# A change to a kernel

A Trainium2 kernel in raw Bass. Each change is traced through the code before it is run; then its result is given, and at the end why.

## The inputs

From the reference program:

~~~python
kernel_name = 'mk_early_fusion_embed_d1_tok_img1024_r4_e29e15'
~~~

The reference program's inputs, by name, type and shape:

~~~text
x: float32 [32, 3, 96, 96]
x_txt: int32 [32, 77]
L0_tok_W: float32 [256, 768]
L0_tok_b: float32 [256]
L0_tok_cls_token: float32 [1, 1, 256]
L0_tok_pos_enc: float32 [1, 37, 256]
L0_txt_tok_emb: float32 [50257, 256]
L0_txt_pos_emb: float32 [5000, 256]
L0_txt_W_in: float32 [4, 1024, 256]
L0_txt_conv_w: float32 [4, 512, 1, 4]
L0_txt_conv_b: float32 [4, 512]
L0_txt_W_B: float32 [4, 64, 512]
L0_txt_W_C: float32 [4, 512, 64]
L0_txt_D_vec: float32 [4, 512]
L0_txt_W_out: float32 [4, 256, 512]
L0_txt_ln_g: float32 [4, 256]
L0_txt_ln_b: float32 [4, 256]
L0_attn_wqk: float32 [256, 128]
L0_attn_bqk: float32 [128]
L0_attn_gamma: float32 [2, 128]
L0_attn_beta: float32 [2, 128]
L0_attn_wv: float32 [256, 256]
L0_attn_bv: float32 [256]
L0_attn_rel_bias: float32 [32]
L0_ffn_w_router: float32 [8, 256]
L0_ffn_w_gate: float32 [8, 512, 256]
L0_ffn_w_up: float32 [8, 512, 256]
L0_ffn_w_down: float32 [8, 256, 512]
L0_ffn_ln_gamma: float32 [256]
L0_ffn_ln_beta: float32 [256]
~~~

## The kernel

This version passes the check below. Parts that the changes do not touch are left out, as marked.

~~~python
from contextlib import ExitStack
import concourse.bass as bass
from concourse import mybir
F32 = mybir.dt.float32
F32R = mybir.dt.float32r
I32 = mybir.dt.int32
U32 = mybir.dt.uint32
ACT = mybir.ActivationFunctionType
ALU = mybir.AluOpType
AX = mybir.AxisListType.X
P = 128
BATCH, TXT, PATCHES = 32, 77, 36
SEQ = 1 + PATCHES + TXT
D = 256
DC = D // P
IN_CH = 768
INNER, STATE, LAYERS = 512, 64, 4
FC = INNER // P
GB = 4
GROUPS = BATCH // GB
STEPS = LAYERS * GROUPS
KEEP = STEPS - GROUPS
GT = GB * TXT
TILE_ROWS = (104, 104, 100)
TILE_AT = (0, 104, 208)
TR = TILE_ROWS[0]
NT = len(TILE_ROWS)
# ... lines 28 to 33 left out
GS = GB * SEQ
EXPERTS, FFN = 8, 512
# ... lines 36 to 44 left out
BIAS_CUT = SEQ // 3
COUNT_STEPS = -(-TOKENS // P)
EPS = 1e-5
DECAY, INP = 0.95, 0.05
# ... lines 49 to 73 left out
        self.eng, self.sem, self.base, self.n, self.per = eng, sem, iteration * per, 0, per
# ... lines 75 to 79 left out
    def wait(self, n):
        self.eng.wait_ge(self.sem, self.base + n)
    def done(self):
        assert self.n == self.per, self.n
def wait(eng, sem, value):
    if not (isinstance(value, int) and value <= 0):
        eng.wait_ge(sem, value)
def settled(eng, sem):
    eng.sem_inc(sem, 1)
# ... lines 89 to 92 left out
def live(step):
    return step is not None
# ... lines 95 to 104 left out
def build(nc, patches, patches_tail, tokens, tok_w, tok_b, cls, pos_enc, tok_emb, pos_emb, w_in, w_b, w_c, w_out,
          small, ln_gb, wqk, wv, bv, rel_bias, w_gate, w_up, w_down, ffn_gb, consts, out):
    ctx = ExitStack()
    with ctx:
        def sb(name, shape, dt=F32):
            return ctx.enter_context(nc.sbuf_tensor(name, shape, dt))
        def sem(name):
            return ctx.enter_context(nc.semaphore(name))
        seq = nc.dram_tensor("seq", (TOKENS, D), F32, kind="Internal").ap()
# ... lines 114 to 140 left out
        def part(arena, cols, shape=None, rows=P):
            v = arena[0:rows, at[0]:at[0] + cols]
            at[0] += cols
            assert at[0] <= arena.shape[1], (at[0], arena.shape)
            return v
        at = [0]
        arena_b = sb("arena_b", [P, 9856])
        at[0] = 0
        u, sg = [], []
        for k in range(2):
            u.append(part(arena_b, FC * GT).rearrange("p (c t) -> p c t", c=FC))
            sg.append(part(arena_b, FC * GT).rearrange("p (c t) -> p c t", c=FC))
        y_full = part(arena_b, FC * GT).rearrange("p (c t) -> p c t", c=FC)
        decay = part(arena_b, GT)
        n = part(arena_b, NT * D, rows=TR).rearrange("p (j d) -> p j d", j=NT)
        stats = part(arena_b, NT * 6, rows=TR).rearrange("p (j s) -> p j s", j=NT)
        mv = part(arena_b, NT * 2, rows=TR).rearrange("p (j s) -> p j s", j=NT)
# ... lines 158 to 183 stand in the diff
            w_hi, w_lo = [], []
            for k in range(2):
# ... lines 186 to 192 stand in the diff
        padbuf = sb("padbuf", [P, EXPERTS + SPARE, ROW])
        at[0] = 0
# ... lines 195 to 199 left out
        H2 = 2 * W_COLS
        h_flat = h_all[:, :, :].rearrange("p b d -> p (b d)")
        at[0] = 0
# ... lines 203 to 209 left out
        at[0] = 0
# ... lines 211 to 228 left out
        before = part(arena_b, GB * 8, rows=SEQ).rearrange("p (k e) -> p k e", k=GB)
# ... lines 230 to 234 left out
        at[0] = 0
# ... lines 236 to 245 left out
        at[0] = 0
# ... lines 247 to 252 left out
        at[0] = 0
# ... lines 254 to 259 left out
        bank = [ctx.enter_context(nc.psum_tensor(f"bank{k}", [P, 512], F32)) for k in range(8)]
        ld_cst = sem("ld_cst")
        ld_text = sem("ld_text")
        ld_text_rest = sem("ld_text_rest")
        ld_layer, split_hi, split_lo = sem("ld_layer"), sem("split_hi"), sem("split_lo")
        split_c_hi, split_c = sem("split_c_hi"), sem("split_c")
# ... lines 266 to 269 left out
        ld_late = sem("ld_late")
        ld_toks = sem("ld_toks")
# ... lines 272 to 278 stand in the diff
        pat_ready = sem("pat_ready")
        zeroed = sem("zeroed")
        bias_seq = sem("bias_seq")
        emb_ready = [sem(f"emb_ready{k}") for k in range(2)]
        ident_ready = sem("ident_ready")
        pe_x, act_acc, dve_conv, dve_tap = sem("pe_x"), sem("act_acc"), sem("dve_conv"), sem("dve_tap")
# ... lines 285 to 290 stand in the diff
        pool_ng, rows_kept = sem("pool_ng"), sem("rows_kept")
        dve_passed, pool_passed, sp_passed, act_passed = (
            sem("dve_passed"), sem("pool_passed"), sem("sp_passed"), sem("act_passed"))
# ... lines 294 to 316 left out
        seq_b = seq.rearrange("(b s) d -> b s d", s=SEQ)
        def conv_w(layer, c, tap):
            return SML(W_CONV + (layer * FC + c) * 4 + tap)
        def group_rows(tile, g):
            return tile[:, bass.ds(g * (NT * D), NT * D)].rearrange("p (j d) -> p j d", j=NT)
        ZEROED = 6
        pieces = []
        for j in range(NT):
            t = TILE_AT[j]
            while t < TILE_AT[j] + TILE_ROWS[j]:
                b, p = divmod(t, TXT)
                m = min(TXT - p, TILE_AT[j] + TILE_ROWS[j] - t)
# ... lines 329 to 335 stand in the diff
                             (wc_raw[0:STATE, :], w_c[:, layer]), (wc_raw[STATE:P, :], w_c[:, layer])):
                eng.dma_start(dst, src).then_inc(ld_layer, 16)
        SPLITS = GROUPS - 2
        SPLIT_COLS = W_COLS // SPLITS
        assert SPLIT_COLS * SPLITS == W_COLS
        def split_part(g):
            return bass.ds(g * SPLIT_COLS - 2 * SPLIT_COLS, SPLIT_COLS)
        def in_half(half, layer, d, cut):
            return half[layer % 2][:, d * 2 * INNER + cut.start:d * 2 * INNER + cut.stop]
        def out_half(half, layer, c):
            return half[layer % 2][:, WIN_COLS + c * D:WIN_COLS + (c + 1) * D]
        B_GATE, B_STATE = 2, 5
        x_bank = lambda c: bank[c % 2]
        wc_bank = lambda c: bank[3 + c % 2]
# ... lines 350 to 354 left out
        def _(sp):
# ... lines 356 to 360 left out
            def store_patches(i, k, seqs=PT_SEQS):
                sp.wait_ge(pat_ready, i + 1)
                for q in range(seqs):
                    sp.dma_start(seq_b[bass.ds(i * PT_SEQS + q, 1), 1:1 + PATCHES, :].rearrange("b s d -> (b s) d"),
                                 pat_out[k][q * PATCHES:(q + 1) * PATCHES, :]).then_inc(seq_stored[k], 16)
            with sp.Fori(0, PT_FULL // 2 - 1) as pair:
                for k in range(2):
                    i = pair * 2 + k
                    sp.wait_ge(pat_mm, i + 1)
                    sp.dma_start(pat[k][:, :, :], patches[bass.ds(i + 2, 1)].rearrange("a p c t -> (a p) c t"))\
# ... lines 371 to 374 left out
            store_patches(PT_FULL - 2, 0)
            store_patches(PT_FULL - 1, 1)
# ... lines 377 to 384 stand in the diff
                sp.wait_ge(split_lo, layer * SPLITS)
                sp.wait_ge(split_c, layer)
# ... lines 387 to 412 stand in the diff
            for dst, src in ((wg_s, w_gate), (wu_s, w_up), (wd_s, w_down)):
                sp.dma_start(dst, src).then_inc(ld_ffn, 16)
# ... lines 415 to 418 left out
            for e in range(EXPERTS):
                row = sp.value_load(padrow_i[0:1, e:e + 1], min_val=e * REGION, max_val=e * REGION + TOKENS)
                sp.dma_start(xrows[bass.ds(row, P), :], padbuf[:, e, :]).then_inc(pad_sent, 16)
# ... lines 422 to 426 left out
            def load_block(j, k):
                row = sp.value_load(row_i[0:1, bass.ds(j, 1)], min_val=0, max_val=XROWS - P)
                sp.dma_start(x_g[k], xrows[bass.ds(row, P), :]).then_inc(x_in[k], 16)
# ... lines 430 to 439 left out
            def final_step(g, k):
                if has(g):
                    wait(sp, y_summed, g - 1)
                    settled(sp, sp_passed)
                    sp.dma_start(y12[k], yrows[bass.ds(g * (2 * GS), 2 * GS)]
# ... lines 445 to 448 left out
        def _(act):
            act.dma_start(tokens_s[:, :], tokens).then_inc(ld_toks, 16)
            act.dma_start(tokb, tok_b.partition_broadcast(PT)).then_inc(ld_pos, 16)
            for q in range(PT_SEQS):
                act.dma_start(posb[q * PATCHES:(q + 1) * PATCHES, :], pos_enc[1:1 + PATCHES, :]).then_inc(ld_pos, 16)
            act.dma_start(cls_s, cls.partition_broadcast(BATCH)).then_inc(ld_pos, 16)
            act.dma_start(pos0, pos_enc[0].partition_broadcast(BATCH)).then_inc(ld_pos, 16)
# ... lines 456 to 463 stand in the diff
            act.dma_start(tab_s[:, :], rel_bias.partition_broadcast(SEQ)).then_inc(ld_attn, 16)
            act.dma_start(bv_s, bv.partition_broadcast(SEQ)).then_inc(ld_attn, 16)
            act.wait_ge(ld_cst, 32)
            for k in range(3):
                act.activation(ident_r[:, k * P:(k + 1) * P], ident, ACT.Copy, scale=(0.0, 1.0, 0.0)[k])\
                    .then_inc(ident_ready, 1)
            def xt_copy(t, g, layer, d):
                act.wait_ge(pe_t, t * 2 + (d + 1))
                wait(act, xt_split, t * 2 + (d - 1))
                hi = xt_hi[:, d, bass.ds(g * GT, GT)]
                if layer < 0:
                    act.activation(x_full[d], bank[7 - d][:, 0:GT], ACT.Copy)
                    act.activation(hi, bank[7 - d][:, 0:GT], ACT.Copy).then_inc(act_xt, 1)
                else:
# ... lines 478 to 488 stand in the diff
                act.activation(w_hi[layer % 2][:, part], w_raw[:, part], ACT.Copy).then_inc(split_hi, parts)
            for d in range(DC):
                xt_copy(0, 0, -1, d)
            with act.Fori(1, GROUPS // 2) as g:
                for d in range(DC):
# ... lines 494 to 499 stand in the diff
            def conv_start(s, c):
                act.wait_ge(pe_x, s * FC + c + 1)
                wait(act, dve_c, (s - 2) * FC + c + 1)
                act.activation(u[s % 2][:, c, :], x_bank(c)[:, 0:GT], ACT.Identity,
# ... lines 504 to 509 stand in the diff
                wait(act, dve_y, (s - 2) * FC + c + 1)
                act.activation(sg[s % 2][:, c, :], bank[B_GATE][:, 0:GT], ACT.Silu).then_inc(act_g, 1)
            def upper_half(s, c):
                act.wait_ge(dve_y, s * FC + c + 1)
                wait(act, pe_o, s)
                act.activation(y_hi[:, c, :], y_full[:, c, :], ACT.Copy).then_inc(act_y, 1)
            def upper_state(s):
# ... lines 517 to 526 stand in the diff
                    conv_silu(b, 3)
                if live(a):
                    gate_silu(a, 0)
# ... lines 530 to 563 left out
            def gate_values(g, half):
                act.wait_ge(a_vm, g * 2 + (half + 1))
                wait(act, a_om, g * 2 - 1 + half)
                act.activation(a_v[:, 2 * half:2 * half + 2, :],
                               bank[3][0:SEQ, :].rearrange("p (k d) -> p k d", k=2), ACT.Silu).then_inc(a_vs, 1)
            def attn_step(g, k):
                if has(g):
                    for d in range(DC):
                        act.wait_ge(a_tr, g * 2 + (d + 1))
                        wait(act, a_vm, g * 2)
                        act.activation(a_nt[:, d, :], bank[d][:, 0:GS], ACT.Copy).then_inc(a_trc, 1)
                if has(g - 2):
                    for d in range(DC):
                        act.wait_ge(m_tr, (g - 2) * 2 + (d + 1))
                        wait(act, m_lm, g - 2)
                        act.activation(m_t[:, d, :], bank[(6, 0)[d]][:, 0:GS], ACT.Copy).then_inc(m_trc, 1)
# ... lines 580 to 583 left out
                if has(g):
                    act.wait_ge(a_qkm, g + 1)
                    wait(act, a_qkd, g)
                    act.activation(a_qk, bank[2][:, 0:GS], ACT.Silu, bias=SML(W_QK)).then_inc(a_qks, 1)
# ... lines 588 to 592 left out
                if has(g - 2):
                    act.wait_ge(m_norm, g - 1)
                    act.activation(a_x[k][1][:, :, 0:D], a_x[k][0][:, :, 0:D], ACT.Copy).then_inc(m_row2, 1)
                if has(g):
                    gate_values(g, 0)
                if has(g - 2):
                    act.wait_ge(m_gap, g - 1)
                    act.activation(gap_tanh, gap, ACT.Tanh, scale=0.5).then_inc(m_wt, 1)
# ... lines 601 to 608 left out
            def gate(j):
                act.wait_ge(f_gm, j + 1)
                wait(act, f_hh, j)
                act.activation(f_sg, bank[0][:, :], ACT.Silu).then_inc(f_silu, 1)
            def back_half(j, k):
# ... lines 614 to 616 left out
                act.activation(f_y[k], bank[4 + k][:, 0:D], ACT.Copy, scale=row_wt[:, k:k + 1]).then_inc(f_yc, 1)
# ... lines 618 to 633 left out
            def final_step(g, k):
                if has(g - 2):
                    act.wait_ge(y_done, g - 1)
                    settled(act, act_passed)
                    act.dma_start(out[bass.ds(g * GB - 2 * GB, GB)].rearrange("b s d -> s b d"),
                                  h_all[:, bass.ds(g * GB - 2 * GB, GB), :]).then_inc(out_sent, 16)
                if has(g):
                    act.wait_ge(y_rstd, g + 1)
                    wait(act, y_done, g - 1)
                    for b in range(GB):
                        i = act.activation(y_n[k][:, b, :], y_sum[k][:, b, :], ACT.Identity, bias=y_rs[k][:, 3, b:b + 1],
                                           scale=y_rs[k][:, 0, b:b + 1])
# ... lines 646 to 648 left out
        def _(pool):
            pool.wait_ge(ld_toks, 16)
            for g in range(GROUPS):
                wait(pool, emb_ready[g % 2], g // 2 * (16 * NT))
# ... lines 653 to 666 left out
            def split_weights(layer, part, upto, parts=1):
                pool.wait_ge(split_hi, upto)
# ... lines 669 to 675 stand in the diff
                pool.tensor_scalar(rstd[:, 1, :], mv[:, :, 1], EPS, None, ALU.add).then_inc(pool_var, 1)
                pool.wait_ge(pool_var, s + 1)
                pool.tensor_tensor(rstd[:, 0, :], rstd[:, 1, :], minus_half[0:TR, 0:NT], ALU.pow).then_inc(pool_rstd, 1)
            def lower_half(s, c):
# ... lines 680 to 695 stand in the diff
                if live(t):
# ... lines 697 to 702 stand in the diff
                if turns:
                    lower_turned(t, 0)
                if live(o):
                    lower_half(o, 2)
                    lower_half(o, 3)
                if turns:
# ... lines 709 to 714 stand in the diff
            def rsqrt(mv_, rs, stats_sem, count, chain, rstd_sem):
                pool.wait_ge(stats_sem, count)
                settled(pool, pool_passed)
# ... lines 718 to 723 left out
            def attn_step(g, k):
                if isinstance(g, int) and g == 0:
                    pool.wait_ge(rows_kept, GROUPS)
# ... lines 727 to 754 left out
            def final_step(g, k):
                if has(g):
# ... lines 757 to 766 left out
                    pool.tensor_scalar(rs[:, 3, :], rs[:, 2, :], -1.0, None, ALU.mult).then_inc(y_rstd, 1)
# ... lines 768 to 774 left out
        def _(pe):
            def patch_tile(i, k, m, turn_):
                pe.wait_ge(ld_pat[k], turn_ * 16 + 16)
                wait(pe, pat_ready, i - 1)
                for c in range(IN_CH // P):
                    mm = pe.matmul(bank[k][0:m, 0:D], pat[k][:, c, 0:m], tokw_s[:, c, :], start=(c == 0),
                                   stop=(c == IN_CH // P - 1))
                mm.then_inc(pat_mm, 1)
            def turn_embedding(g):
                for d in range(DC):
                    pe.wait_ge(dve_n, g * NT + NT)
                    wait(pe, act_xt, g * 2 + (d - 1))
                    for j in range(NT):
                        m = TILE_ROWS[j]
                        mm = pe.transpose(bank[7 - d][:, TILE_AT[j]:TILE_AT[j] + m], n[0:m, j, d * P:(d + 1) * P],
                                          ident[0:m, 0:m])
                    mm.then_inc(pe_t, 1)
# ... lines 792 to 798 left out
            with pe.Fori(2, PT_FULL // 2) as pair:
                for k in range(2):
                    turn_embedding(pair * 2 + (k - 2))
                    patch_tile(pair * 2 + k, k, PT, pair)
# ... lines 803 to 809 stand in the diff
                pairs = [(w, x, d) for d in range(DC) for w, x in ((w_hi, xt_hi), (w_lo, xt_hi), (w_hi, xt_lo))]
                for k, (w, x, d) in enumerate(pairs):
                    mm = pe.matmul(out_, in_half(w, layer, d, slice(c * P, (c + 1) * P)), x[:, d, cols],
                                   start=(k == 0), stop=(k == len(pairs) - 1))
                return mm
            def input_chunk(s, c):
                wait(pe, dve_tap, s * FC + c - 1)
                in_product(s, c, x_bank(c)[:, 0:GT]).then_inc(pe_x, 1)
            def gate_chunk(s, c):
                wait(pe, act_g, s * FC + c)
                in_product(s, FC + c, bank[B_GATE][:, 0:GT]).then_inc(pe_g, 1)
            def state_in(s, t):
                if live(t) and t < KEEP:
# ... lines 823 to 841 stand in the diff
                for j in range(NT):
                    tile = bass.ds(s % GROUPS * GT + TILE_AT[j], TILE_ROWS[j])
                    for d in range(DC):
                        for half in (xt_hi, xt_lo):
                            pe.matmul(out_tile(j), half[:, d, tile], ident_r[:, (1 - d) * P:(1 - d) * P + D],
                                      start=(j != 1 and d == 0 and half is xt_hi), stop=False, skip_group_check=True)
            def out_product(s, y, w, c, j, stop=False):
                return pe.matmul(out_tile(j), y[:, c, TILE_AT[j]:TILE_AT[j] + TILE_ROWS[j]], out_half(w, s // GROUPS, c),
                                 start=False, stop=stop, skip_group_check=True)
# ... lines 851 to 856 left out
            def out_lower(s):
                for c in range(FC):
                    pe.wait_ge(pool_y, s * FC + c + 1)
                    for j in range(NT):
                        mm = out_product(s, y_lo, w_hi, c, j, stop=(c == FC - 1))
                mm.then_inc(pe_o, 1)
            def turn(t, d):
# ... lines 864 to 868 left out
                for j in range(NT):
                    m = TILE_ROWS[j]
                    mm = pe.transpose(bank[B_STATE][:, TILE_AT[j]:TILE_AT[j] + m], n[0:m, j, d * P:(d + 1) * P],
                                      ident[0:m, 0:m])
                mm.then_inc(pe_t, 1)
            def text_step(i, a, b, o, t):
# ... lines 875 to 893 left out
                if turns:
                    turn(t, 1)
# ... lines 896 to 903 stand in the diff
                if live(a):
                    input_chunk(a, 3)
# ... lines 906 to 912 left out
            def values(g, half):
                wait(pe, a_vs, g * 2 + half)
                for b in range(2 * half, 2 * half + 2):
# ... lines 916 to 918 left out
                    mm = pe.matmul(bank[3][0:SEQ, (b % 2) * D:(b % 2 + 1) * D], ones[0:1, :], bv_s[0:1, :], start=False,
                                   stop=True)
                mm.then_inc(a_vm, 1)
            def attended(g, half):
# ... lines 923 to 928 left out
                for b in range(2 * half, 2 * half + 2):
                    mm = pe.matmul(bank[(5, 2)[half]][0:SEQ, (b % 2) * D:(b % 2 + 1) * D], a_w[:, b * SEQ:(b + 1) * SEQ],
                                   a_v[:, b, :], start=True, stop=True)
                mm.then_inc(a_om, 1)
            def turn_routed(g, k, d):
# ... lines 934 to 936 left out
                for b in range(GB):
                    mm = pe.transpose(bank[(6, 0)[d]][:, b * SEQ:(b + 1) * SEQ], a_x[k][0][:, b, d * P:(d + 1) * P],
                                      ident[0:SEQ, 0:SEQ])
                mm.then_inc(m_tr, 1)
            def attn_step(g, k):
                if has(g - 1):
                    pe.wait_ge(a_qkd, g)
                    wait(pe, a_sa, g - 1)
                    for b in range(GB):
                        cut = slice(b * SEQ, (b + 1) * SEQ)
                        mm = pe.matmul(bank[4][0:SEQ, cut], a_k[:, cut], a_q[:, cut], start=True, stop=True)
                    mm.then_inc(a_sm, 1)
                if has(g):
                    pe.wait_ge(a_norm, g + 1)
                    for d in range(DC):
                        wait(pe, a_trc, g * 2 + (d - 1))
                        for b in range(GB):
                            mm = pe.transpose(bank[d][:, b * SEQ:(b + 1) * SEQ], a_n[:, b, d * P:(d + 1) * P],
                                              ident[0:SEQ, 0:SEQ])
                        mm.then_inc(a_tr, 1)
                if has(g):
                    pe.wait_ge(a_trc, g * 2 + 2)
                    wait(pe, a_h2, g * 2 - 2)
                    for d in range(DC):
                        mm = pe.matmul(bank[2][:, 0:GS], wqk_s[:, d, :], a_nt[:, d, :], start=(d == 0),
                                       stop=(d == DC - 1))
                    mm.then_inc(a_qkm, 1)
# ... lines 964 to 968 left out
                if has(g - 2):
                    pe.wait_ge(m_trc, (g - 2) * 2 + 2)
                    wait(pe, m_slot, g - 2)
                    for b in range(GB):
                        for d in range(DC):
                            at_ = W_R + d * EXPERTS
                            mm = pe.matmul(bank[7][0:SEQ, b * 8:(b + 1) * 8], m_t[:, d, b * SEQ:(b + 1) * SEQ],
                                           sml[:, at_:at_ + EXPERTS], start=(d == 0), stop=(d == DC - 1))
                    mm.then_inc(m_lm, 1)
# ... lines 978 to 993 left out
            def turn_block(j, k, turn_):
                pe.wait_ge(x_in[k], turn_ * 16 + 16)
                wait(pe, f_trc, j)
                for d in range(DC):
                    mm = pe.transpose(bank[2][:, d * P:(d + 1) * P], x_g[k][:, d * P:(d + 1) * P], ident)
                mm.then_inc(f_tr, 1)
            def gate_up(j, k):
                e = pe.value_load(expert_i[0:1, bass.ds(j, 1)], min_val=0, max_val=EXPERTS - 1)
                pe.wait_ge(f_trc, j + 1)
                for q, w, sig, free in ((0, wg_s, f_gm, f_silu), (1, wu_s, f_um, f_hh)):
                    wait(pe, free, j)
                    for d in range(DC):
                        mm = pe.matmul(bank[q][:, :], x_gt[k][:, d, :], w[:, d, bass.ds(e * FFN, FFN)], start=(d == 0),
                                       stop=(d == DC - 1))
                    mm.then_inc(sig, 1)
            def turn_hidden(j, k):
                pe.wait_ge(f_hh, j + 1)
                wait(pe, f_htc, j)
                for c in range(FC):
                    mm = pe.transpose(bank[3][:, c * P:(c + 1) * P], f_h[:, c * P:(c + 1) * P], ident)
                mm.then_inc(f_hm, 1)
            def down(j, k):
# ... lines 1016 to 1018 left out
                for c in range(FC):
                    mm = pe.matmul(bank[4 + k][:, 0:D], f_ht[k][:, c, :], wd_s[:, c, bass.ds(e * D, D)], start=(c == 0),
                                   stop=(c == FC - 1))
                mm.then_inc(f_dm, 1)
# ... lines 1023 to 1041 left out
        def _(dve):
# ... lines 1043 to 1046 left out
            def patch_tile(i, k, m, turn_):
                dve.wait_ge(pat_mm, i + 1)
                wait(dve, seq_stored[k], turn_ * (16 * PT_SEQS))
                dve.tensor_tensor(pat_out[k][0:m, :], bank[k][0:m, 0:D], posb[0:m, :], ALU.add).then_inc(pat_ready, 1)
            def embed(g, k, turn_):
                rows = group_rows(xtok, g)
                dve.wait_ge(emb_ready[k], turn_ * (16 * NT) + 16 * NT)
# ... lines 1054 to 1064 left out
            def bias_part(third):
                c = bias_chain
                cut = slice(third * BIAS_CUT, (third + 1) * BIAS_CUT)
# ... lines 1068 to 1072 left out
                else:
                    dve.wait_ge(ld_attn, 64)
                    dve.wait_ge(dve_n, GROUPS * NT)
# ... lines 1076 to 1088 left out
            dve.wait_ge(ld_txt_pos, 16 * PIECES)
# ... lines 1090 to 1094 left out
            with dve.Fori(2, PT_FULL // 2) as pair:
# ... lines 1096 to 1098 left out
                    split_input(pair * 2 + (k - 2))
            bias_part(0)
            patch_tile(PT_FULL - 1, 1, PT, PT_FULL // 2 - 1)
# ... lines 1102 to 1111 stand in the diff
                for tap in which:
                    if tap == 2:
# ... lines 1114 to 1117 left out
                    dve.scalar_tensor_tensor(acc[:, :, back_:TXT], x[:, :, 0:TXT - back_], conv_w(s // GROUPS, c, tap),
                                             acc[:, :, back_:TXT], ALU.mult, ALU.add)\
                        .then_inc(dve_conv if tap else dve_tap, 1)
            def skip(s, c):
                dve.wait_ge(pe_c, s * FC + c + 1)
                y1 = wc_bank(c)[:, 0:GT]
                dve.scalar_tensor_tensor(y1, u[s % 2][:, c, :], SML(W_D + s // GROUPS * FC + c), y1, ALU.mult, ALU.add)\
                    .then_inc(dve_c, 1)
            def gated(s, c):
# ... lines 1127 to 1129 left out
                dve.tensor_tensor(y_full[:, c, :], wc_bank(c)[:, 0:GT], sg[s % 2][:, c, :], ALU.mult).then_inc(dve_y, 1)
            def scan(s):
                dve.wait_ge(pe_b, s + 1)
# ... lines 1133 to 1140 stand in the diff
                for j in range(NT):
                    dve.bn_stats(stats[0:TILE_ROWS[j], j, :], out_tile(j)).then_inc(dve_bn, 1)
            def row_moments(s):
                wait(dve, pool_rstd, s)
                for j in range(NT):
                    m = TILE_ROWS[j]
                    dve.wait_ge(dve_bn, s * NT + j + 1)
                    last = dve.bn_aggr(mv[0:m, j, :], stats[0:m, j, :])
                last.then_inc(dve_stats, 1)
            def row_norm(t):
# ... lines 1151 to 1153 left out
                wait(dve, pool_ng, t - KEEP)
                for j in range(NT):
                    m = TILE_ROWS[j]
                    last = dve.tensor_scalar(n[0:m, j, :], out_tile(j), mv[0:m, j, 0:1], rstd[0:m, 0, j:j + 1],
                                             ALU.subtract, ALU.mult)
                last.then_inc(rows_n, 1)
            def text_step(i, a, b, o, t):
# ... lines 1161 to 1187 left out
                if live(a):
                    taps(a, 1, (1, 0))
# ... lines 1190 to 1195 stand in the diff
                if live(o):
                    row_stats(o)
# ... lines 1198 to 1203 left out
            rows_of = lambda g: h_all[:, bass.ds(g * GB, GB), :]
            def norm_stats(src, st, mv_, chain, stats_sem):
                for b in range(GB):
                    settled(dve, dve_passed)
# ... lines 1208 to 1227 left out
            def scale_scores(g):
# ... lines 1229 to 1231 left out
                dve.scalar_tensor_tensor(v3(a_arg), v3(bank[4][0:SEQ, 0:GS]), 1.0 / (SEQ * LAP_STD), wide(bias_t[:, :]),
                                         ALU.mult, ALU.add).then_inc(a_rec, 1)
# ... lines 1234 to 1238 left out
                dve.tensor_tensor(v3(a_rc), v3(a_rc), wide(causal), ALU.mult).then_inc(a_rec, 1)
            def weigh(g):
                dve.wait_ge(a_er, g + 1)
                dve.wait_ge(a_rec, g * 3 + 3)
                dve.tensor_tensor(a_w, a_w, a_rc, ALU.mult).then_inc(a_at, 1)
            def add_attended(g, half):
                dve.wait_ge(a_om, g * 2 + (half + 1))
# ... lines 1246 to 1260 left out
            def choose(g, chain):
# ... lines 1262 to 1272 left out
                dve.tensor_tensor(gap, top[:, :, 0], top[:, :, 1], ALU.subtract).then_inc(m_gap, 1)
# ... lines 1274 to 1289 left out
            def place_rows(g, k, chain):
# ... lines 1291 to 1295 left out
                for r in range(2):
                    v = chain.inc(dve.tensor_tensor(picked[r], place, one[r], ALU.mult))
# ... lines 1298 to 1302 left out
                toks = cst[0:SEQ, bass.ds(g * GB + C_TOK, GB)]
# ... lines 1304 to 1306 left out
                for r in range(2):
                    i = dve.tensor_scalar(a_x[k][r][:, :, D + 1], gap_tanh, 0.5 - r, 0.5, ALU.mult, ALU.add)
                i.then_inc(m_slot, 1)
                chain.done()
            def attn_step(g, k):
                if has(g - 1):
                    scale_scores(g - 1)
                    weigh(g - 1)
                if has(g + 1):
                    norm_ahead(g + 1)
# ... lines 1317 to 1326 left out
                    norm_ahead_stats(g + 2)
                if isinstance(g, int) and g == 1:
# ... lines 1329 to 1335 stand in the diff
            norm_ahead(0)
            norm_ahead_stats(1)
            group_steps(dve, attn_step, GROUPS // 2 - 2)
# ... lines 1339 to 1372 left out
            def hidden(j, k):
# ... lines 1374 to 1376 left out
                dve.tensor_tensor(f_h, bank[1][:, :], f_sg, ALU.mult).then_inc(f_hh, 1)
# ... lines 1378 to 1410 left out
            dve.wait_ge(h2b, BATCH)
# ... lines 1412 to 1440 left out
    rows = lambda w, chunks: w.reshape(chunks, P, -1).transpose(1, 0, 2)
# ... lines 1442 to 1482 left out
~~~

## The check

Each version is built for the chip and then run in the instruction-level simulator with its race detector on. The run must end, and the outputs must be finite and agree with the reference within bounds. A version can fail by a data race, a semaphore race, a deadlock, NaN or inf, wrong values, a read of memory that it has not written, or a refusal by the build. The simulator fills memory that was never written with NaN and refuses most reads of bytes that still belong to an earlier tile.

## Change 1, to the kernel above

~~~diff
--- before.py
+++ after.py
@@ -158,26 +158,33 @@
         rstd = part(arena_b, 2 * NT, rows=TR).rearrange("p (k j) -> p k j", k=2)
         x_full = [part(arena_b, GT) for _ in range(DC)]
         pos_s = arena_b[0:TR, at[0]:at[0] + NT * D].rearrange("p (j d) -> p j d", j=NT)
+        kept = [arena_b[0:TR, at[0] + k * NT * D:at[0] + (k + 1) * NT * D].rearrange("p (j d) -> p j d", j=NT)
+                for k in range(2)]
+        assert at[0] + 2 * NT * D <= arena_b.shape[1]
         one_hot = part(arena_b, BIAS_CUT * 32, rows=SEQ).rearrange("p (i b) -> p i b", b=32)
         tokens_s = sb("tokens_s", [TR, GROUPS * NT], I32)
         with ExitStack() as text_memory:
             def text_sb(name, shape, dt=F32):
                 return text_memory.enter_context(nc.sbuf_tensor(name, shape, dt))
-            TEXT_COLS = GROUPS * NT * D + LAYERS * FC * P + 2 * D
+            TEXT_COLS = LAYERS * FC * P // 2 + 2 * D
             text_a = text_sb("text_a", [P, TEXT_COLS])
             at[0] = 0
-            xtok = part(text_a, GROUPS * NT * D, rows=TR)
-            wb_s = part(text_a, LAYERS * FC * P).rearrange("p (l c n) -> p l c n", l=LAYERS, c=FC)
+            wb_s = part(text_a, LAYERS * FC * STATE).rearrange("p (l c n) -> p l c n", l=LAYERS, c=FC)
             gb_s = part(text_a, 2 * D, rows=TR).rearrange("p (s d) -> p s d", s=2)
             xt_hi = text_sb("xt_hi", [P, DC, BATCH * TXT], F32R)
             xt_lo = text_sb("xt_lo", [P, DC, BATCH * TXT], F32R)
             hs_halves = text_sb("hs_halves", [P, 2, GT], F32R)
-            hs_hi, hs_lo = hs_halves[:, 0, :], hs_halves[0:STATE, 1, :]
-            wc_halves = [text_sb(f"wc_halves{k}", [P, INNER], F32R) for k in range(2)]
+            hs_hi, hs_low = hs_halves[:, 0, :], hs_halves[:, 1, :]
+            wb_halves = text_sb("wb_halves", [P, LAYERS * FC, 2, STATE], F32R)
+            wc_halves = [text_sb(f"wc_halves{k}", [P, 2, INNER], F32R) for k in range(2)]
             wc_raw = text_sb("wc_raw", [P, INNER])
+            ident_r = text_sb("ident_r", [P, 3 * P], F32R)
+            with ExitStack() as embed_memory:
+                xtok = embed_memory.enter_context(nc.sbuf_tensor("xtok", [TR, GROUPS * NT * D], F32))
             y_hi = text_sb("y_hi", [P, FC, GT], F32R)
             y_lo = text_sb("y_lo", [P, FC, GT], F32R)
-            ident_r = text_sb("ident_r", [P, 3 * P], F32R)
+            u_halves = [text_sb(f"u_halves{k}", [P, 2, FC, GT], F32R) for k in range(2)]
+            assert GROUPS * NT * D <= 6 * FC * GT
             WIN_COLS, WOUT_COLS = DC * 2 * INNER, FC * D
             W_COLS = WIN_COLS + WOUT_COLS
             w_raw = text_sb("w_raw", [P, W_COLS])
@@ -186,7 +193,8 @@
                 w_hi.append(text_sb(f"w_hi{k}", [P, W_COLS], F32R))
                 w_lo.append(text_sb(f"w_lo{k}", [P, W_COLS], F32R))
         FFN_COLS = DC * EXPERTS * FFN * 2 + FC * EXPERTS * D + 2 * D
-        BEFORE_HALVES = TEXT_COLS + 2 * DC * BATCH * TXT + 2 * GT + 3 * INNER + 2 * FC * GT + 3 * P + W_COLS
+        BEFORE_HALVES = (TEXT_COLS + 2 * DC * BATCH * TXT + 2 * GT + LAYERS * FC * P + 5 * INNER + 6 * FC * GT + 3 * P
+                         + W_COLS)
         assert FFN_COLS <= BEFORE_HALVES
         arena_a = sb("arena_a", [P, BEFORE_HALVES])
         h_all = sb("h_all", [SEQ, BATCH, D])
@@ -272,7 +280,7 @@
         ld_pat = [sem(f"ld_pat{k}") for k in range(2)]
         ld_ffn = sem("ld_ffn")
         ld_h = sem("ld_h")
-        seq_stored = [sem(f"seq_stored{k}") for k in range(3)]
+        seq_stored = [sem(f"seq_stored{k}") for k in range(4)]
         posb_ready = sem("posb_ready")
         cls_ready = sem("cls_ready")
         pat_mm = sem("pat_mm")
@@ -285,6 +293,7 @@
         pe_g, act_g, act_u = sem("pe_g"), sem("act_g"), sem("act_u")
         pe_b, dve_scan, act_hs, dve_hs = sem("pe_b"), sem("dve_scan"), sem("act_hs"), sem("dve_hs")
         pe_c, dve_c, dve_y = sem("pe_c"), sem("dve_c"), sem("dve_y")
+        act_uh, pool_ul, act_wb, dve_wb = sem("act_uh"), sem("pool_ul"), sem("act_wb"), sem("dve_wb")
         act_y, pool_y, pe_o = sem("act_y"), sem("pool_y"), sem("pe_o")
         dve_bn, dve_stats, pool_var, pool_rstd = sem("dve_bn"), sem("dve_stats"), sem("pool_var"), sem("pool_rstd")
         dve_n, rows_n, pe_t, act_xt = sem("dve_n"), sem("rows_n"), sem("pe_t"), sem("act_xt")
@@ -329,7 +338,6 @@
                 pieces.append((j, t - TILE_AT[j], m, b, p))
                 t += m
         PIECES = len(pieces)
-        text_weights = ((wb_s[:, :, :, 0:STATE], w_b), (wb_s[:, :, :, STATE:P], w_b))
         def load_layer(eng, layer):
             for dst, src in ((w_raw[:, 0:WIN_COLS].rearrange("p (c n) -> p c n", c=DC), w_in[:, layer]),
                              (w_raw[:, WIN_COLS:].rearrange("p (c n) -> p c n", c=FC), w_out[:, layer]),
@@ -377,8 +385,7 @@
             store_patches(PT_FULL, 0, PT_TAIL // PATCHES)
             sp.wait_ge(cls_ready, 1)
             sp.dma_start(seq_b[:, 0, :], cls_s).then_inc(seq_stored[1], 16)
-            for dst, src in text_weights:
-                sp.dma_start(dst[:, 1:LAYERS], src[:, 1:LAYERS]).then_inc(ld_text_rest, 16)
+            sp.dma_start(wb_s[:, 1:LAYERS], w_b[:, 1:LAYERS]).then_inc(ld_text_rest, 16)
             sp.wait_ge(seq_stored[0], 16 * (PT_SEQS * (PT_FULL // 2) + PT_TAIL // PATCHES))
             sp.wait_ge(seq_stored[1], 16 * (PT_SEQS * (PT_FULL // 2) + 1))
             for layer in range(1, LAYERS):
@@ -387,26 +394,23 @@
                 load_layer(sp, layer)
             def store_text(g):
                 sp.wait_ge(rows_kept, g + 1)
-                settled(sp, sp_passed)
-                rows = group_rows(xtok, g)
+                rows = kept[g % 2]
                 for j, r0, m, b, p in pieces:
-                    sp.dma_start(seq_b[bass.ds(g * GB + b, 1), 1 + PATCHES + p:1 + PATCHES + p + m, :]
-                                 .rearrange("b s d -> (b s) d"), rows[r0:r0 + m, j, :]).then_inc(seq_stored[2], 16)
+                    sp.dma_start(seq_b[g * GB + b, 1 + PATCHES + p:1 + PATCHES + p + m, :], rows[r0:r0 + m, j, :])\
+                        .then_inc(seq_stored[2], 16)
             def load_fused(g):
-                sp.wait_ge(seq_stored[2], g * (16 * PIECES) + 16 * PIECES)
-                settled(sp, sp_passed)
                 wait(sp, ld_h, g * 16)
                 settled(sp, sp_passed)
                 sp.dma_start(h_all[:, bass.ds(g * GB, GB), :],
                              seq_b[bass.ds(g * GB, GB)].rearrange("b s d -> s b d")).then_inc(ld_h, 16)
-            store_text(0)
-            load_fused(0)
-            with sp.Fori(1, GROUPS // 2) as g:
+            for g in range(GROUPS // 2):
                 store_text(g)
+                sp.wait_ge(seq_stored[2 + g % 2], 16 * PIECES * (g // 2 + 1))
                 load_fused(g)
-            with sp.Fori(GROUPS // 2, GROUPS) as g:
+            for g in range(GROUPS // 2, GROUPS):
                 store_text(g)
-            sp.wait_ge(seq_stored[2], 16 * PIECES * GROUPS)
+            sp.wait_ge(seq_stored[3], 16 * PIECES * GROUPS // 2)
+            sp.wait_ge(seq_stored[2], 16 * PIECES * GROUPS // 2)
             with sp.Fori(GROUPS // 2, GROUPS) as g:
                 load_fused(g)
             sp.dma_start(ffn_s, ffn_gb.partition_broadcast(SEQ)).then_inc(ld_late, 16)
@@ -456,8 +460,7 @@
             for j, r0, m, b, p in pieces:
                 act.dma_start(pos_s[r0:r0 + m, j, :], pos_emb[p:p + m, :]).then_inc(ld_txt_pos, 16)
             load_layer(act, 0)
-            for dst, src in text_weights:
-                act.dma_start(dst[:, 0:1], src[:, 0:1]).then_inc(ld_text, 16)
+            act.dma_start(wb_s[:, 0:1], w_b[:, 0:1]).then_inc(ld_text, 16)
             act.dma_start(gb_s[:, :, :], ln_gb[LAYERS - 1].partition_broadcast(TR)).then_inc(ld_text, 16)
             act.dma_start(wqk_s[:, :, :], wqk).then_inc(ld_attn, 16)
             act.dma_start(wv_s[:, :, :], wv).then_inc(ld_attn, 16)
@@ -478,11 +481,16 @@
                     gain, bias = (SML(W_LN + (layer * DC + d) * 2 + k) for k in range(2))
                     act.activation(x_full[d], bank[B_STATE][:, 0:GT], ACT.Identity, bias=bias, scale=gain)
                     act.activation(hi, bank[B_STATE][:, 0:GT], ACT.Identity, bias=bias, scale=gain).then_inc(act_xt, 1)
+            def split_w_b(first, last):
+                cut = slice(first * FC, last * FC)
+                act.activation(wb_halves[:, cut, 0, :], wb_s[:, first:last].rearrange("p l c n -> p (l c) n"), ACT.Copy)\
+                    .then_inc(act_wb, 1)
             def split_w_c(layer):
                 act.wait_ge(ld_layer, 64 * (layer + 1))
                 if layer >= 2:
                     act.wait_ge(pe_c, (layer - 1) * GROUPS * FC)
-                act.activation(wc_halves[layer % 2][:, :], wc_raw[:, :], ACT.Copy, scale=INP).then_inc(split_c_hi, 1)
+                for k in range(2):
+                    act.activation(wc_halves[layer % 2][:, k, :], wc_raw[:, :], ACT.Copy, scale=INP).then_inc(split_c_hi, 1)
             def split_weights(layer, part, parts=1):
                 if layer >= 2:
                     act.wait_ge(pe_o, (layer - 1) * GROUPS)
@@ -494,6 +502,8 @@
                     xt_copy(g, g, -1, d)
             split_w_c(0)
             split_weights(0, slice(0, W_COLS), SPLITS)
+            act.wait_ge(ld_text, 32)
+            split_w_b(0, 1)
             with act.Fori(GROUPS // 2, GROUPS) as g:
                 for d in range(DC):
                     xt_copy(g, g, -1, d)
@@ -504,6 +514,8 @@
                                bias=SML(W_CB + s // GROUPS * FC + c), scale=conv_w(s // GROUPS, c, 3)).then_inc(act_acc, 1)
             def conv_silu(s, c):
                 act.wait_ge(dve_tap, s * FC + c + 1)
+                wait(act, pe_b, s - 1)
+                act.activation(u_halves[s % 2][:, 0, c, :], u[s % 2][:, c, :], ACT.Silu).then_inc(act_uh, 1)
                 act.activation(u[s % 2][:, c, :], u[s % 2][:, c, :], ACT.Silu).then_inc(act_u, 1)
             def gate_silu(s, c):
                 act.wait_ge(pe_g, s * FC + c + 1)
@@ -517,10 +529,14 @@
                 act.wait_ge(dve_scan, s + 1)
                 wait(act, pe_c, s * FC)
                 act.activation(hs_hi, bank[B_STATE][:, 0:GT], ACT.Copy).then_inc(act_hs, 1)
+                act.activation(hs_low[0:STATE, :], bank[B_STATE][0:STATE, 0:GT], ACT.Copy).then_inc(act_hs, 1)
             def turned(t, d):
                 xt_copy(t + GROUPS, t % GROUPS, t // GROUPS, d)
             def text_step(i, a, b, o, t):
                 turns = live(t) and t < KEEP
+                if i == 2:
+                    act.wait_ge(ld_text_rest, 16)
+                    split_w_b(1, LAYERS)
                 if live(a):
                     conv_start(a, 0)
                 if live(b):
@@ -669,7 +685,7 @@
                 pool.tensor_tensor(w_lo[layer % 2][:, part], w_raw[:, part], w_hi[layer % 2][:, part].bitcast(F32),
                                    ALU.subtract).then_inc(split_lo, parts)
             split_weights(0, slice(0, W_COLS), SPLITS, SPLITS)
-            pool.wait_ge(ld_text, 48)
+            pool.wait_ge(ld_text, 32)
             def row_scale(s):
                 pool.wait_ge(dve_stats, s + 1)
                 wait(pool, rows_n, s)
@@ -680,16 +696,22 @@
                 pool.wait_ge(act_y, s * FC + c + 1)
                 pool.tensor_tensor(y_lo[:, c, :], y_full[:, c, :], y_hi[:, c, :].bitcast(F32), ALU.subtract)\
                     .then_inc(pool_y, 1)
+            def lower_u(s, c):
+                pool.wait_ge(act_u, s * FC + c + 1)
+                pool.tensor_tensor(u_halves[s % 2][:, 1, c, :], u[s % 2][:, c, :], u_halves[s % 2][:, 0, c, :].bitcast(F32),
+                                   ALU.subtract).then_inc(pool_ul, 1)
             def lower_turned(t, d):
                 pool.wait_ge(act_xt, (t + GROUPS) * DC + d + 1)
                 cols = bass.ds(t % GROUPS * GT, GT)
                 pool.tensor_tensor(xt_lo[:, d, cols], x_full[d], xt_hi[:, d, cols].bitcast(F32), ALU.subtract)\
                     .then_inc(xt_split, 1)
             def keep_rows(t):
-                rows = group_rows(xtok, t % GROUPS)
+                g = t - KEEP
+                rows = kept[g % 2]
                 pool.wait_ge(rows_n, t + 1)
+                wait(pool, seq_stored[2 + g % 2], 16 * PIECES * (g // 2))
                 pool.tensor_tensor(rows, n, gb_s[:, 0:1, :].broadcast_to([TR, NT, D]), ALU.mult).then_inc(pool_ng, 1)
-                pool.wait_ge(pool_ng, t - KEEP + 1)
+                pool.wait_ge(pool_ng, g + 1)
                 pool.tensor_tensor(rows, rows, gb_s[:, 1:2, :].broadcast_to([TR, NT, D]), ALU.add).then_inc(rows_kept, 1)
             def text_step(i, a, b, o, t):
                 turns = live(t) and t < KEEP
@@ -697,6 +719,8 @@
                     row_scale(t)
                 if i == STEPS + 2:
                     norm_ahead(0)
+                if live(b):
+                    lower_u(b, 3)
                 if live(o):
                     lower_half(o, 0)
                     lower_half(o, 1)
@@ -709,6 +733,9 @@
                     lower_turned(t, 1)
                 elif live(t):
                     keep_rows(t)
+                if live(a):
+                    for c in range(FC - 1):
+                        lower_u(a, c)
                 if live(a) and a < KEEP and a % GROUPS >= 2:
                     layer = a // GROUPS + 1
                     split_weights(layer, split_part(a % GROUPS), layer * SPLITS + a % GROUPS - 1)
@@ -803,7 +830,6 @@
             patch_tile(PT_FULL, 0, PT_TAIL, PT_FULL // 2)
             pe.wait_ge(pat_ready, PT_FULL + 1)
             pe.wait_ge(act_xt, 2 * GROUPS)
-            pe.wait_ge(ld_text, 48)
             pe.wait_ge(ident_ready, 3)
             def in_product(s, c, out_):
                 layer, cols = s // GROUPS, slice(s % GROUPS * GT, (s % GROUPS + 1) * GT)
@@ -823,19 +849,25 @@
                     pe.wait_ge(act_xt, (t + GROUPS) * DC + 2)
                 wait(pe, dve_hs, s)
                 for c in range(FC):
-                    pe.wait_ge(act_u, s * FC + c + 1)
-                    mm = pe.matmul(bank[B_STATE][:, 0:GT], wb_s[:, s // GROUPS, c, :], u[s % 2][:, c, :],
-                                   start=(c == 0), stop=(c == FC - 1))
+                    w = wb_halves[:, s // GROUPS * FC + c, :, :].rearrange("p k n -> p (k n)")
+                    pe.wait_ge(act_uh, s * FC + c + 1)
+                    pe.matmul(bank[B_STATE][:, 0:GT], w, u_halves[s % 2][:, 0, c, :], start=(c == 0), stop=(c == FC - 1),
+                              skip_group_check=True)
+                for c in range(FC):
+                    w = wb_halves[:, s // GROUPS * FC + c, 0, :]
+                    pe.wait_ge(pool_ul, s * FC + c + 1)
+                    mm = pe.matmul(bank[B_STATE][0:STATE, 0:GT], w, u_halves[s % 2][:, 1, c, :], start=False,
+                                   stop=(c == FC - 1), skip_group_check=True)
                 mm.then_inc(pe_b, 1)
             def state_out(s, chunks):
                 wc = wc_halves[s // GROUPS % 2]
-                pe.wait_ge(act_hs, s + 1)
+                pe.wait_ge(act_hs, 2 * s + 2)
                 for c in chunks:
                     wait(pe, dve_y, s * FC + c - 1)
-                    pe.matmul(wc_bank(c)[:, 0:GT], wc[:, c * P:(c + 1) * P], hs_hi, start=True, stop=False)
+                    pe.matmul(wc_bank(c)[:, 0:GT], wc[:, 0, c * P:(c + 1) * P], hs_hi, start=True, stop=False)
                 pe.wait_ge(dve_hs, s + 1)
                 for c in chunks:
-                    pe.matmul(wc_bank(c)[:, 0:GT], wc[0:STATE, c * P:(c + 1) * P], hs_lo, start=False, stop=True)\
+                    pe.matmul(wc_bank(c)[:, 0:GT], wc[:, 1, c * P:(c + 1) * P], hs_low, start=False, stop=True)\
                         .then_inc(pe_c, 1)
             def residual(s):
                 wait(pe, rows_n, s)
@@ -896,8 +928,8 @@
                 if live(o):
                     out_upper(o)
                 if live(b):
-                    if b == GROUPS:
-                        pe.wait_ge(ld_text_rest, 32)
+                    if b in (0, GROUPS):
+                        pe.wait_ge(dve_wb, b // GROUPS + 1)
                     state_in(b, t)
                 if live(o):
                     out_lower(o)
@@ -1102,10 +1134,15 @@
             patch_tile(PT_FULL, 0, PT_TAIL, PT_FULL // 2)
             dve.wait_ge(zeroed, ZEROED)
             def split_w_c(layer):
-                dve.wait_ge(split_c_hi, layer + 1)
-                low = wc_halves[layer % 2][STATE:P, :]
-                dve.scalar_tensor_tensor(low, wc_raw[STATE:P, :], INP, low.bitcast(F32), ALU.mult, ALU.subtract)\
+                dve.wait_ge(split_c_hi, 2 * layer + 2)
+                low = wc_halves[layer % 2][0:STATE, 1, :]
+                dve.scalar_tensor_tensor(low, wc_raw[0:STATE, :], INP, low.bitcast(F32), ALU.mult, ALU.subtract)\
                     .then_inc(split_c, 1)
+            def split_w_b(first, last, k):
+                cut = slice(first * FC, last * FC)
+                dve.wait_ge(act_wb, k + 1)
+                dve.tensor_tensor(wb_halves[:, cut, 1, :], wb_s[:, first:last].rearrange("p l c n -> p (l c) n"),
+                                  wb_halves[:, cut, 0, :].bitcast(F32), ALU.subtract).then_inc(dve_wb, 1)
             def taps(s, c, which=(2, 1, 0)):
                 acc = u[s % 2][:, c, :].rearrange("p (b t) -> p b t", b=GB)
                 x = x_bank(c)[:, 0:GT].rearrange("p (b t) -> p b t", b=GB)
@@ -1133,8 +1170,8 @@
                 state = bank[B_STATE][:, 0:GT]
                 dve.tensor_tensor_scan(state, decay, state, 0.0, ALU.mult, ALU.add).then_inc(dve_scan, 1)
             def lower_state(s):
-                dve.wait_ge(act_hs, s + 1)
-                dve.tensor_tensor(hs_lo, bank[B_STATE][0:STATE, 0:GT], hs_hi[0:STATE, :].bitcast(F32), ALU.subtract)\
+                dve.wait_ge(act_hs, 2 * s + 2)
+                dve.tensor_tensor(hs_low[STATE:P, :], bank[B_STATE][0:STATE, 0:GT], hs_hi[0:STATE, :].bitcast(F32), ALU.subtract)\
                     .then_inc(dve_hs, 1)
             def row_stats(s):
                 dve.wait_ge(pe_o, s + 1)
@@ -1190,6 +1227,8 @@
                     taps(a, 2)
                 if i < 2:
                     bias_part(i + 1)
+                if i in (0, 2):
+                    split_w_b(*((0, 1, 0) if i == 0 else (1, LAYERS, 1)))
                 if live(b):
                     scan(b)
                     lower_state(b)
@@ -1329,7 +1368,8 @@
                     dve.wait_ge(pad_zero, 1)
                     dve.tensor_copy(padbuf[:, :, D], cst[:, C_PADDEST:C_PADDEST + EXPERTS + SPARE])\
                         .then_inc(pad_ready, 1)
-                    dve.wait_ge(rows_kept, GROUPS)
+                    for k in range(2):
+                        dve.wait_ge(seq_stored[2 + k], 16 * PIECES * GROUPS // 2)
                 if has(g - 1):
                     routed_norm(g - 1, 1 - k)
             text_iterations(text_step)
~~~

### Trace

1. The hunks, in order.
 - Layout: `kept` (two [104,3,256] tiles) is added over `pos_s`/`one_hot` in `arena_b`. `wb_s` halves, and `xtok` moves under `y_hi`/`y_lo`/`u_halves`. `wb_halves` and `u_halves` are new, `wc_halves` doubles, and `hs_lo` becomes the 128-row `hs_low`.
 - `BEFORE_HALVES` is restated.
 - Semaphores: `seq_stored` grows to four; `act_uh`, `pool_ul`, `act_wb` and `dve_wb` are new.
 - `text_weights` goes, and one `wb_s` DMA each feeds `ld_text` and `ld_text_rest`.
 - SP: `store_text` now runs in Python loops over `kept`, with `load_fused` for groups 0–3 in the first of them.
 - ACT: `split_w_b`, two-part `split_w_c`, split Silu, second `act_hs` copy.
 - Pool: `lower_u`, `keep_rows` into `kept`.
 - PE: `state_in` in f32r halves on bank 5, `state_out` with `hs_low`.
 - DVE: `split_w_c`, `split_w_b`, `lower_state` into rows 64–127, waits on `seq_stored[2]` and `[3]`.

2. Sizes, with GT = 308. Columns before `w_hi` are:
 - text_a 1024+512 = 1536
 - xt 9856
 - hs 616
 - wb_halves 2048
 - wc_halves plus raw 2560
 - ident_r 384
 - y plus u_halves 2464+4928 = 7392
 - w_raw 3072

 The sum is 27464, and the new `BEFORE_HALVES` gives the same, so `h_all` still begins where `w_hi[0]` begins. `xtok` needs 6144 of 7392. The old total was 26632, so growth is 832 columns, 3328 bytes. The full SBUF total cannot be formed because other tensors are in omitted lines.

3. `kept` in `arena_b`: u and sg 4928, y_full 1232, decay 308, n 768, stats/mv/rstd 30, x_full 616 give 7882. Adding 1536 gives 9418, at most 9856. Could `kept` overwrite live `one_hot`? The last `bias_part` runs at i=1, and `kept` is first written at t=24 after `pool.wait_ge(rows_n, t + 1)`, a later DVE event. Closed.

4. `xtok` under `u_halves`: is an embedding row read after the new tile is written? ACT's first write follows `act.wait_ge(dve_tap, s * FC + c + 1)`. That tap follows the embedding in DVE program order, and its `pe_x` follows PE's wait for all `act_xt`. `y_hi` comes later still. The tail no longer uses `xtok`. Closed.

5. Weight counts. `ld_text` gets `wb_s[:, 0:1]` and `gb_s`, 32 in all; ACT and Pool wait 32. `ld_text_rest` gets 16; ACT waits 16 at i=2. ACT writes hi (`act_wb` 1, then 2); DVE at i=0 and i=2 waits `k + 1`, reads `wb_s` ordered through ACT, and raises `dve_wb`. PE waits 1 at b=0 and 2 at b=8. PE needs no direct `ld_text`, since it no longer reads `wb_s`. Closed.

6. u halves, s=0: ACT writes hi after the tap, then u in place with `act_u`. Pool's `lower_u` waits `act_u`, which ACT's strict FIFO puts after the hi write, and raises `pool_ul`. For s=2, slot 0 is reused after `wait(act, pe_b, s - 1)`, i.e. `pe_b` ≥ 1, the end of `state_in(0)`. Pool's low write inherits this through `act_u`. At s=31, `pe_b` ≥ 30 covers s=29. Could `conv_start(s+2)` overwrite u while Pool still reads it? It waits `dve_c` of s, which follows `pe_c`, then the scan, then `pe_b`, which followed every `pool_ul` of s. Closed.

7. Does the Pool order deadlock? PE's `state_in(b)` needs `lower_u(b, 3)`, which follows `row_scale(t)`. For t < KEEP, `state_in` already waits `act_xt` of that turned t, which itself needs `row_scale(t)`. Chunks 0–2 come at the end of the previous Pool step, after `keep_rows` or `lower_turned`, and need only `act_u` of that step. The printed ACT, PE and DVE order shows nothing in that step needing a later Pool instruction. Parts of those step bodies are omitted; no printed cycle exists.

8. Bank 5 arithmetic. The first four matmuls use [hi|lo] as 128 columns: rows 0–63 get w_hi·u_hi, rows 64–127 get w_lo·u_hi. The next four add w_hi·u_lo on rows 0–63 with `start=False`. The Trainium skill's PSUM page says a matmul without `first_mm` adds where the bit is set, and the first group set it. The scan is linear, so each half can be scanned separately.

9. State output. `wc[:,0]` is hi(C) on both halves, times `hs_hi`, both scanned halves rounded. `wc[:,1]` is lo(C) over hi(C), times `hs_low`, hi(top) over lo(top). The sum contains C_hi·top_hi, C_hi·bottom_hi, C_lo·top_hi and C_hi·top_lo. Missing terms are second order. The formula is right.

10. Writers of these tiles. Both `wc` halves are written on 128 rows, then DVE replaces rows 0–63 of half 1 after `split_c_hi` 2·layer+2. `wc_raw[0:STATE]` is loaded by the printed `load_layer`. `hs_low[0:STATE]` is by ACT, `hs_low[STATE:P]` by DVE after `act_hs` 2s+2, so ACT and DVE do not meet on bank 5. ACT's reuse waits `pe_c` s·FC. PE waits 2s+2 and `dve_hs` s+1.

11. Is `hs_low[STATE:P]` from inputs at partition 0 legal? One input is PSUM and one SBUF, so the two-SBUF-input quadrant hazard does not apply. The Trainium skill's VectorE page tracks input and output start quadrants separately, holding an instruction when they change, which treats differing starts as ordinary. The span is 64 rows from 64. No fault found.

12. Stores. Groups 0, 2, 4, 6 use `seq_stored[2]` and the odd groups use `[3]`. `keep_rows` for g=2 waits 16·PIECES, for g=6 48·PIECES, so two generations never mix on one semaphore and `kept[g % 2]` is free. SP waits 16·PIECES·(g//2+1) before loading groups 0–3, then 64·PIECES on both. The text steps use Python integers (`t < KEEP`, `i == 2`), so list indexing works. SP waits `rows_kept` directly ahead of the DMA, as `store_patches` does with `pat_ready`; dropping `settled` leaves no missing data wait.

13. Reuse after the text phase. `wg_s` and its neighbours load after SP saw `rows_kept` 8 and all stores. That chain follows the last `rows_n`, `pe_o`, `pe_b` and `pool_ul`, so new text tiles are dead. `ffn_s`, if it ends `FFN_COLS`, falls at 24576–25088, inside `w_raw` (24392–27464), dead by then.

14. Attention tiles in `arena_b` over `kept`: DVE now waits for both store semaphores at g=1, which also imply `rows_kept`. Whether an earlier attention write falls in columns 7882–9418 before the last stores finish depends on omitted layout lines; nothing printed shows one.

15. No fault follows from the printed code. The riskiest access is reuse of `kept` and its columns; `wait(pool, seq_stored[2 + g % 2], ...)` closes the reuse, and the DVE waits guard the attention phase. The remaining exposure is step 14's unseen layout and the unseen space total. A pass is forecast.

Verdict before the run: it passes the check (chance of passing: 79 in 100).

### Result

The version deadlocked.

~~~text
DeadlockException: Deadlock detected!
simulate(): machine quiescent with 45 timeline(s) still parked — deadlock:
  core 0 I-12688: parked on SemWait { wait: SyncWait { sync_type: semaphore, id: 156, ant_name: Some("pool_rstd"), wait_mode: sem_ge_imm, wait_value: Some(29), wait_reg: None }, receive_overhead_ns: 11 }
  core 0 I-195: parked on SemWait { wait: SyncWait { sync_type: semaphore, id: 122, ant_name: Some("seq_stored3"), wait_mode: sem_ge_imm, wait_value: Some(96), wait_reg: None }, receive_overhead_ns: 0 }
  core 0 I-2561: parked on SemWait { wait: SyncWait { sync_type: semaphore, id: 145, ant_name: Some("dve_y"), wait_mode: sem_ge_imm, wait_value: Some(119), wait_reg: None }, receive_overhead_ns: 4 }
  core 0 I-3859: parked on SemWait { wait: SyncWait { sync_type: semaphore, id: 122, ant_name: Some("seq_stored3"), wait_mode: sem_ge_imm, wait_value: Some(96), wait_reg: None }, receive_overhead_ns: 35 }
  core 0 I-9150: parked on SemWait { wait: SyncWait { sync_type: semaphore, id: 158, ant_name: Some("rows_n"), wait_mode: sem_ge_imm, wait_value: Some(29), wait_reg: None }, receive_overhead_ns: 29 }
[cut]
~~~

## Trying a fix

The printed waits on `seq_stored3` ask for 96: SP in iteration g=1, 16·PIECES·(g//2+1) with six pieces, and Pool's `keep_rows` for g=3, 16·PIECES·(g//2). In `store_text` the line `.then_inc(seq_stored[2], 16)` adds every group's stores to semaphore 2, so no printed line ever raises `seq_stored3`; step 12 took the alternation for granted. SP stops after storing group 1, and Pool stops at t=27. No `row_scale(28)` follows, so `pool_rstd` stays at 28, and the waits for `pool_rstd` 29, `rows_n` 29 and `dve_y` 119 follow from that. The rest of the message is cut. The repair can count each store on its buffer's semaphore. Changing the increment mends every waiter at once and keeps buffer generations apart; the other printed waits already alternate.

~~~diff
--- before.py
+++ after.py
@@ -398,5 +398,5 @@
                 for j, r0, m, b, p in pieces:
                     sp.dma_start(seq_b[g * GB + b, 1 + PATCHES + p:1 + PATCHES + p + m, :], rows[r0:r0 + m, j, :])\
-                        .then_inc(seq_stored[2], 16)
+                        .then_inc(seq_stored[2 + g % 2], 16)
             def load_fused(g):
                 wait(sp, ld_h, g * 16)
~~~

Each semaphore now receives four groups of 96, reaching the 384 that SP and DVE await. The next use of a buffer is stored only after Pool's wait for the previous use, so no uncounted increment overtakes a wait. The patch adds no space. The stall hid the last groups, the reload and the attention phase; an omitted layout line could still put an early attention write over `kept` before its stores have read it. That is the main risk. Chance of passing: 84 in 100.

The patched version failed with a data race.

~~~text
RaceCondition: Single-core race (core 0)
WRITE(arena_b) without proper synchronization with prior op READ(arena_b) that updates seq_stored3 to 368, but this WRITE only waited on seq_stored3 >= 288. The prior op is SDMA packets on HWDGE queue of SP (qSPDynamicHW) engines 0 (#110 on engine 0).
Prior Instruction I-245 :  SP DMACopy out=[dt.float32@seq_set+898816:[[256, 23], [1, 256]]] in=[dt.float32@arena_b_set+9162:[[9856, 23], [1, 256]]] queue=qSPDynamicHW mode=Copy oob_is_err=True cce_op=AluOpType.bypass single_packet=False ant_dge_precooked=True  update:S[seq_stored3]+=16
Current Instruction I-12939 : DVE BNStats out=[dt.float32@arena_b_set+9368:[[9856, 114], [1, 6]]] in=[dt.float32@h_all_set:[[8192, 114], [1, 256]]]  update:S[m_bn]++1
~~~

### A second try, on top of the first

The first fault is gone: `seq_stored3` rises, and a second fault that the stall hid now shows. SP's DMA reads `kept[1]`, columns 8650–9418 of `arena_b`, for one of the last stores on that semaphore. A DVE BNStats that raises `m_bn` writes column 9368 after only 288, the count inherited from Pool's `keep_rows` for group 7; all stores make 384. DVE's wait for 384 exists, but near the end of attention step g=1. The routed statistics of group 0 likely run in lines 1317–1326, ahead of it. Step 14 left this open. The wait has to precede them. The top of DVE's step g=0 covers every step. The moved loop takes another variable than `k`, since `k` is the step's buffer argument.

~~~diff
--- before.py
+++ after.py
@@ -1349,4 +1349,7 @@
                 chain.done()
             def attn_step(g, k):
+                if isinstance(g, int) and g == 0:
+                    for q in range(2):
+                        dve.wait_ge(seq_stored[2 + q], 16 * PIECES * GROUPS // 2)
                 if has(g - 1):
                     scale_scores(g - 1)
@@ -1369,6 +1372,4 @@
                     dve.tensor_copy(padbuf[:, :, D], cst[:, C_PADDEST:C_PADDEST + EXPERTS + SPARE])\
                         .then_inc(pad_ready, 1)
-                    for k in range(2):
-                        dve.wait_ge(seq_stored[2 + k], 16 * PIECES * GROUPS // 2)
                 if has(g - 1):
                     routed_norm(g - 1, 1 - k)
~~~

DVE now holds 384 on both semaphores before any write of its attention steps, and what other engines derive from those writes inherits it. The stores need only text work and `rows_kept`; Pool's `norm_ahead(0)` should need nothing from DVE's steps, so no cycle is expected. Writes before step 0 have already run without a report. An omitted write by another engine that does not depend on DVE, or a later fault still hidden, remains possible. Chance of passing: 80 in 100.

The patched version passed the check.

The run confirms both patches together against the check; the patched version was not run on a chip, and the two hunks of the second try were not run apart. It cures both faults. The try's placing of the routed statistics is a guess at left-out lines. The wait also holds DVE's attention step g=0 until the last stores finish, which is more than the reported write needs if that guess holds.

## Why change 1 failed

A wait is met only by increments on the very semaphore it names, and it orders only what its engine runs after it, with what waits on that work. Before the change one semaphore counted every text store, and the stored rows lay in `xtok`, outside `arena_b`, so attention writes to `arena_b` could not touch them. A chip would hang on the first fault as well: the Trainium skill's page on debugging hangs lists an unsatisfiable set of semaphore waits as a cause.

The trace in hindsight. Step 12 went wrong. It states "Groups 0, 2, 4, 6 use `seq_stored[2]` and the odd groups use `[3]`", and from that concludes that two generations never mix. That was read off the waits and the `kept[g % 2]` indexing; the increment, with its constant index, was never quoted. Searching the printed code for a producer of `seq_stored[3]` would have found none: `store_patches` uses k of 0 or 1, and the class-token store uses `[1]`.

The same assumption weakens two other steps. Step 7 answers the question of a deadlock in Pool's order without testing `keep_rows`' own wait. Step 13 relies on SP having seen all stores, which it never does.

Step 14 named the place of the second fault, a write to the columns of `kept` before the last stores finish, but left it open. It did not list what DVE runs ahead of its two waits, which stand late in step g=1. Step 15 is then false in saying that no fault follows from the printed code, that the DVE waits guard the attention phase, and that `wait(pool, seq_stored[2 + g % 2], ...)` closes the reuse: for odd groups from g=3 on that wait cannot be met. The column sums in steps 2 and 3 recount correctly.

To carry over. When a change splits one semaphore into several, quote the increment line itself, evaluate its index for each of them, and match it to every wait on that element before calling the wait protective; then check that the wait stands ahead of every write it is meant to hold back, in that engine's order or through later semaphores.
